# A change to a kernel

A Trainium2 kernel in Tile for eight cores. Each change is traced through the code before it is run; then its result is given, and at the end why.

## The inputs

From the reference program:

~~~python
kernel_name = 'mk_seq_postln_d1_jaxref_r4_426656'
~~~

The reference program's inputs, by name, type and shape, before any split over the cores:

~~~text
L0_attn_x: bfloat16 [4, 512, 512]
L0_attn_Wk: bfloat16 [512, 512]
L0_attn_Wv: bfloat16 [512, 512]
L0_attn_Wo: bfloat16 [512, 512]
L0_attn_ln_gamma: bfloat16 [512]
L0_attn_ln_beta: bfloat16 [512]
L0_ffn_w_gate: bfloat16 [512, 8]
L0_ffn_w_gate_up: bfloat16 [8, 512, 512]
L0_ffn_w_down: bfloat16 [8, 256, 512]
L0_ffn_w_sh_gate_up: bfloat16 [512, 2048]
L0_ffn_w_sh_down: bfloat16 [1024, 512]
~~~

## The kernel

This version passes the check below.

~~~python
import numpy as np
import ml_dtypes
from concourse import mybir, bass
from concourse.libnrt import PhysicalAddress, get_dma_mask_from_physical, logical_to_physical_core_id
BF = mybir.dt.bfloat16
HF = mybir.dt.float16
F32 = mybir.dt.float32
U32 = mybir.dt.uint32
ALU = mybir.AluOpType
ACTF = mybir.ActivationFunctionType
E = mybir.EngineType
ETA = 2.0 / (16 * 32)
EPS = 1e-5
NPRE = 4
WARM = 7
GRP = [list(range(8))]
def input_shard_spec():
    return {"L0_attn_x": (("core_a", "core_b"), "hbm", None)}
def _tables():
    inv = 1.0 / 10000.0 ** (np.arange(0, 32, 2, dtype=np.float32) / 32)
    t = np.arange(512, dtype=np.float32)
    fr = t[:, None] * inv[None, :]
    emb = np.concatenate([fr, fr], -1)
    cos, sin = np.cos(emb), np.sin(emb)
    sin = np.concatenate([-sin[:, :16], sin[:, 16:]], -1)
    cs = np.stack([cos, sin], 1)
    tab = np.zeros((2, 128, 132), np.float16)
    for half in range(2):
        blk = cs[half * 256:(half + 1) * 256].reshape(2, 128, 2, 32).transpose(1, 0, 2, 3)
        tab[half, :, :128] = blk.reshape(128, 128)
        tab[half, :, 128] = half
    return tab
def kernel(tc, ins, outs):
    nc = tc.nc
    x_d = ins["L0_attn_x"][0]
    tab_d = nc.inline_tensor(_tables(), name="ropetab")
    eye = np.eye(128, dtype=np.float32)
    id_d = nc.inline_tensor(eye.astype(ml_dtypes.bfloat16), name="ident")
    idh_d = nc.inline_tensor(eye.astype(np.float16), name="identh")
    SP, ACT, DVE, PE, POOL = nc.sync, nc.scalar, nc.vector, nc.tensor, nc.gpsimd
    with tc.sbuf_pool(name="cst", bufs=1) as cst, tc.sbuf_pool(name="att", bufs=1) as att, \
            tc.sbuf_pool(name="wrk", bufs=2) as wrk, tc.sbuf_pool(name="wts", bufs=1) as wts, \
            tc.psum_pool(name="psA", bufs=1) as psA, \
            tc.manual_schedule(engines={E.PE, E.DVE, E.Activation, E.Pool, E.SP}):
        x_sb = att.tile([128, 2, 512], BF, name="x_sb")
        w_in = {nm: att.tile([128, 4, 512], BF, name=nm) for nm in ("Wk", "Wv", "Wo")}
        ident = cst.tile([128, 128], BF, name="ident_sb")
        ident_h = cst.tile([128, 128], HF, name="ident_h")
        tab = cst.tile([128, 132], HF, name="tab")
        flag = cst.tile([128, 1], F32, name="flag")
        gam = cst.tile([128, 4], BF, name="gam")
        bet = cst.tile([128, 4], BF, name="bet")
        wgate = cst.tile([128, 4, 8], BF, name="wgate")
        SP.dma_start(out=x_sb[:], in_=x_d.rearrange("(t p) d -> p t d", p=128))
        ACT.dma_start(out=ident[:], in_=id_d[:, :])
        def load_w(nm):
            src = ins["L0_attn_" + nm].rearrange("(o p) d -> p o d", p=128)
            SP.dma_start(out=w_in[nm][:, 0:2], in_=src[:, 0:2])
            SP.dma_start(out=w_in[nm][:, 2:4], in_=src[:, 2:4])
        load_w("Wk")
        half = ACT.partition_id() % 2
        ACT.dma_start(out=tab[:], in_=tab_d[bass.ds(half, 1), :, :].rearrange("o p f -> (o p) f"))
        load_w("Wv")
        SP.dma_start(out=ident_h[:], in_=idh_d[:, :])
        load_w("Wo")
        with nc.allow_non_contiguous_dma(reason="tiny"):
            SP.dma_start(out=gam[:], in_=ins["L0_attn_ln_gamma"].rearrange("(k p) -> p k", p=128))
            SP.dma_start(out=bet[:], in_=ins["L0_attn_ln_beta"].rearrange("(k p) -> p k", p=128))
        SP.dma_start(out=wgate[:], in_=ins["L0_ffn_w_gate"].rearrange("(k p) e -> p k e", p=128))
        m1 = flag[:]
        gus, dns, wdma = [], [], []
        sgu_d = ins["L0_ffn_w_sh_gate_up"].rearrange("(k p) (u n f) -> p n k u f", p=128, u=2, n=4)
        sdn_d = ins["L0_ffn_w_sh_down"].rearrange("(n k p) h -> p n k h", p=128, k=2)
        gu_d = ins["L0_ffn_w_gate_up"].rearrange("e (k p) (u f) -> p e k u f", p=128, u=2)
        dn_d = ins["L0_ffn_w_down"].rearrange("e (k p) h -> p e k h", p=128)
        for n in range(12):
            gus.append(wts.tile([128, 4, 2, 256], BF, name=f"gu{n}"))
            dns.append(wts.tile([128, 2, 512], BF, name=f"dn{n}"))
        def load_ffn(n):
            g, d = gus[n], dns[n]
            if n < 4:
                for k in range(4):
                    wdma.append(SP.dma_start(out=g[:, k], in_=sgu_d[:, n, k]))
                wdma.append(SP.dma_start(out=d[:], in_=sdn_d[:, n]))
            else:
                wdma.append(SP.dma_start(out=g[:].rearrange("p k u f -> p k (u f)"), in_=gu_d[:, n - 4].rearrange("p k u f -> p k (u f)")))
                wdma.append(SP.dma_start(out=d[:], in_=dn_d[:, n - 4]))
        for n in range(NPRE):
            load_ffn(n)
        ngx = [att.tile([128, 4, 4, 128], HF, name=f"ngx{t}") for t in range(2)]
        qx = [att.tile([128, 16, 4, 32], HF, name=f"qx{t}") for t in range(2)]
        edx = [att.tile([128, 3, 4, 128], HF, name=f"edx{t}") for t in range(2)]
        e6x = att.tile([128, 4, 128], HF, name="e6x")
        fx = att.tile([128, 4, 128], HF, name="fx")
        ux = att.tile([128, 4, 128], HF, name="ux")
        abx = att.tile([128, 4, 8, 128], HF, name="abx")
        winx = att.tile([128, 4, 128], HF, name="winx")
        n256 = cst.tile([128, 4, 128], HF, name="n256")
        idm = cst.tile([128, 128], HF, name="idm")
        mhalf = cst.tile([128, 1], F32, name="mhalf")
        ones = cst.tile([128, 128], HF, name="ones")
        dum = cst.tile([128, 1], F32, name="dum")
        warm = att.tile([128, 512], BF, name="warm")
        DVE.memset(warm[:], 0.0)
        DVE.memset(dum[:], 0.0)
        ACT.activation(dum[:], dum[:], ACTF.Silu)
        DVE.memset(mhalf[:], -0.5)
        DVE.memset(ngx[0][:], 0.0)
        DVE.memset(ngx[1][:], 0.0)
        POOL.memset(qx[0][:], 0.0)
        POOL.memset(edx[0][:], 0.0)
        POOL.memset(edx[1][:], 0.0)
        POOL.tensor_scalar(n256[:], ident_h[:].unsqueeze(1).to_broadcast([128, 4, 128]), -256.0, None, op0=ALU.mult)
        POOL.memset(qx[1][:], 0.0)
        POOL.memset(e6x[:], 0.0)
        POOL.memset(abx[:, 0:2], 0.0)
        POOL.memset(ones[:], 1.0)
        gam32 = cst.tile([128, 4], F32, name="gam32")
        POOL.tensor_copy(gam32[:], gam[:])
        POOL.tensor_copy(flag[:], tab[:, 128:129])
        betr = cst.tile([128, 4, 128], BF, name="betr")
        POOL.tensor_copy(betr[:], bet[:].unsqueeze(2).to_broadcast([128, 4, 128]))
        iot = cst.tile([128, 8], F32, name="iot")
        POOL.iota(iot[:], pattern=[[1, 8]], base=0, channel_multiplier=0, allow_small_or_imprecise_dtypes=True)
        om = cst.tile([128, 1], F32, name="om")
        POOL.tensor_scalar(om[:], m1, -1.0, 1.0, op0=ALU.mult, op1=ALU.add)
        POOL.tensor_scalar(idm[:], ident_h[:], om[:], None, op0=ALU.mult)
        rc = att.tile([128, 4, 32], F32, name="rc")
        wo_sb = att.tile([128, 4, 32], F32, name="wo_sb")
        got0 = wts.tile([128, 8, 512], BF, name="got0")
        got1 = wts.tile([128, 2, 8, 256], BF, name="got1")
        yo = att.tile([128, 2, 2, 256], BF, name="yo")
        pools = {"s": psA}
        def bank(nm, dt=F32, tag="s"):
            return pools[tag].tile([128, 512], dt, name=nm, tag=tag, bufs=4)
        def copy(eng, out, in_):
            if eng is ACT:
                return ACT.copy(out, in_)
            return eng.tensor_copy(out, in_)
        def g4(ap, k=4):
            return ap.rearrange("p (k i) -> p k i", k=k)
        def apart(insts):
            for n1, i1 in enumerate(insts):
                for i0 in insts[:n1]:
                    if i0.ins.engine != i1.ins.engine:
                        tc.declare_no_dep(i1.ins, i0.ins, reason="different quadrants")
        p = bank("warmp")
        for i in range(WARM):
            PE.matmul(p[:], lhsT=warm[:, 0:128], rhs=warm[:], start=True, stop=True)
        xT = att.tile([128, 4, 256], BF, name="xT")
        for t in range(2):
            p = bank(f"xTp{t}", BF)
            for k in range(4):
                PE.transpose(p[:, k * 128:(k + 1) * 128], x_sb[:, t, k * 128:(k + 1) * 128], ident[:])
            copy(DVE if t == 0 else ACT, xT[:, :, t * 128:(t + 1) * 128], g4(p[:]))
        wT = {nm: att.tile([128, 4, 512], BF, name=nm + "T") for nm in ("Wk", "Wv", "Wo")}
        def w_transpose(nm, o, eng):
            p = bank(f"{nm}p{o}", BF, "s")
            for k in range(4):
                PE.transpose(p[:, k * 128:(k + 1) * 128], w_in[nm][:, o, k * 128:(k + 1) * 128], ident[:])
            copy(eng, wT[nm][:, :, o * 128:(o + 1) * 128], g4(p[:]))
        def proj_part(p, nm, t, o):
            for k in range(4):
                PE.matmul(p[:, o * 128:(o + 1) * 128], lhsT=xT[:, k, t * 128:(t + 1) * 128], rhs=wT[nm][:, k, o * 128:(o + 1) * 128], start=(k == 0), stop=(k == 3))
        def proj(nm, t):
            p = bank(f"{nm}ps{t}")
            for k in range(4):
                PE.matmul(p[:], lhsT=xT[:, k, t * 128:(t + 1) * 128], rhs=wT[nm][:, k, :], start=(k == 0), stop=(k == 3))
            return p
        kv = [att.tile([128, 2, 512], HF, name=f"kv{t}") for t in range(2)]
        kT = [att.tile([128, 4, 128], HF, name=f"kT{t}") for t in range(2)]
        def rope(t, src):
            t1 = wrk.tile([128, 16, 32], HF, name="t1")
            t2 = wrk.tile([128, 16, 2, 16], HF, name="t2")
            cosb = tab[:, t * 64:t * 64 + 32].unsqueeze(1).to_broadcast([128, 16, 32])
            s1 = tab[:, t * 64 + 32:t * 64 + 48].unsqueeze(1).to_broadcast([128, 16, 16])
            s2 = tab[:, t * 64 + 48:t * 64 + 64].unsqueeze(1).to_broadcast([128, 16, 16])
            pv = src.rearrange("p (h a i) -> p h a i", h=16, a=2)
            DVE.tensor_mul(t1[:], src.rearrange("p (h d) -> p h d", h=16), cosb)
            DVE.tensor_mul(t2[:, :, 0], pv[:, :, 1], s1)
            DVE.tensor_mul(t2[:, :, 1], pv[:, :, 0], s2)
            DVE.tensor_add(kv[t][:, 0], t1[:].rearrange("p h d -> p (h d)"), t2[:].rearrange("p h a i -> p (h a i)"))
        def kT_tr(t, eng):
            p = bank(f"kTp{t}", HF)
            for g in range(4):
                PE.transpose(p[:, g * 128:(g + 1) * 128], kv[t][:, 0, g * 128:(g + 1) * 128], ident_h[:])
            copy(eng, kT[t][:], g4(p[:]))
        def gram(t):
            gq = gpool.tile([128, 4, 4, 128], F32, name=f"gq{t}", tag="q")
            for g in range(4):
                for j in range(4):
                    kh = kT[t][32 * j:32 * j + 32, g, :]
                    PE.matmul(gq[:, j, g], lhsT=kh, rhs=kh, start=True, stop=True)
            return gq
        def gram_evac(t, gq, engs):
            ii = []
            for a in range(4):
                blk = (slice(32 * a, 32 * a + 16), slice(None), slice(None), slice(32 * a + 16, 32 * a + 32))
                if engs[a] is DVE:
                    ii.append(DVE.tensor_scalar(ngx[t][blk], gq[blk], ETA, None, op0=ALU.mult))
                else:
                    ii.append(ACT.mul(ngx[t][blk], gq[blk], ETA))
            apart(ii)
        gctx = tc.psum_pool(name="psG", bufs=1)
        gpool = gctx.__enter__()
        w_transpose("Wk", 0, DVE)
        w_transpose("Wk", 1, ACT)
        w_transpose("Wk", 2, DVE)
        kp0 = bank("kp0")
        proj_part(kp0, "Wk", 0, 0)
        w_transpose("Wk", 3, ACT)
        for o in range(1, 4):
            proj_part(kp0, "Wk", 0, o)
        kp1 = proj("Wk", 1)
        rope(0, kp0[:])
        bbx = [att.tile([128, 2, 8, 128], HF, name=f"bbx{i}", tag=("Wk", "WkT")[i]) for i in range(2)]
        POOL.memset(bbx[0][:], 0.0)
        POOL.memset(bbx[1][:], 0.0)
        POOL.memset(abx[:, 2:4], 0.0)
        POOL.memset(winx[:], 0.0)
        kraw = wrk.tile([128, 512], HF, name="kraw", bufs=1)
        ACT.copy(kraw[:], kp1[:])
        w_transpose("Wv", 0, ACT)
        rope(1, kraw[:])
        kT_tr(0, ACT)
        w_transpose("Wv", 1, ACT)
        w_transpose("Wv", 2, ACT)
        gq0 = gram(0)
        w_transpose("Wv", 3, ACT)
        kT_tr(1, DVE)
        vp0 = proj("Wv", 0)
        gram_evac(0, gq0, (DVE, DVE, ACT, ACT))
        ACT.copy(kv[0][:, 1], vp0[:])
        gq1 = gram(1)
        vp1 = proj("Wv", 1)
        gram_evac(1, gq1, (DVE, ACT, DVE, ACT))
        ACT.copy(kv[1][:, 1], vp1[:])
        w_transpose("Wo", 0, ACT)
        gctx.__exit__(None, None, None)
        bctx = tc.psum_pool(name="psB", bufs=1)
        pools["b"] = bctx.__enter__()
        p_sb = [att.tile([128, 512], HF, name=f"p_sb{t}") for t in range(2)]
        r_sb = [att.tile([128, 512], HF, name=f"r_sb{t}") for t in range(2)]
        def pq(t):
            for hh in range(2):
                p = bank(f"pq{t}{hh}")
                for h8 in range(8):
                    h = hh * 8 + h8
                    g, j = divmod(h, 4)
                    PE.matmul(p[:, h8 * 64:(h8 + 1) * 64].rearrange("p (u d) -> p u d", u=2), lhsT=ngx[t][:, j, g, :],
                              rhs=kv[t][:, :, h * 32:(h + 1) * 32], start=True, stop=True)
                pv = p[:].rearrange("p (h u d) -> p h u d", u=2, d=32)
                sl = slice(hh * 256, hh * 256 + 256)
                def hd(ap):
                    return ap[:, sl].rearrange("p (h d) -> p h d", d=32)
                DVE.tensor_sub(hd(p_sb[t]), hd(kv[t][:, 0]), pv[:, :, 0])
                ACT.copy(hd(r_sb[t]), pv[:, :, 1])
        def q_out(t, engs):
            for a in range(4):
                rows = slice(32 * a, 32 * a + 32)
                engs[a].tensor_sub(qx[t][rows, :, a, :], kv[t][rows, 1, :].rearrange("p (h d) -> p h d", d=32), r_sb[t][rows, :].rearrange("p (h d) -> p h d", d=32))
        def a_mats(t):
            aq = pools["b"].tile([128, 4, 4, 128], F32, name=f"aq{t}", tag="q", bufs=1)
            PE.matmul(aq[:, 0].rearrange("p g i -> p (g i)"), lhsT=ident_h[:], rhs=n256[:].rearrange("p g i -> p (g i)"), start=True, stop=False)
            for a in (1, 2, 3, 0):
                rows = slice(32 * a, 32 * a + 32)
                for g in range(4):
                    gs = slice(g * 128, g * 128 + 128)
                    kk, pp = kv[t][rows, 0, gs], p_sb[t][rows, gs]
                    if a == 0:
                        PE.matmul(aq[:, 0, g], lhsT=kk, rhs=pp, start=False, stop=(g == 3))
                    else:
                        PE.matmul(aq[:, a, g], lhsT=pp, rhs=kk, start=True, stop=True)
            return aq
        def scaled(eng, dst, src, c):
            if eng is ACT:
                return ACT.mul(dst, src, c)
            return eng.tensor_scalar(dst, src, c, None, op0=ALU.mult)
        def quads(dst, src, c, engs):
            ii = []
            for j in range(4):
                q = slice(32 * j, 32 * j + 32)
                ii.append(scaled(engs[j], dst[q, ..., q], src[q, ..., q], c))
            apart(ii)
        sa = att.tile([128, 3, 8, 32], HF, name="sa")
        sb = att.tile([128, 4, 8, 32], HF, name="sb")
        bb = att.tile([128, 4, 8, 32], F32, name="bb")
        def a_evac(t, aq, engs, engs0):
            quads(edx[t][:], aq[:, 1:4], -ETA, engs)
            ii = []
            for j in range(4):
                q = slice(32 * j, 32 * j + 32)
                ii.append(scaled(engs0[j], sa[q, 0, t * 4:t * 4 + 4], aq[q, 0, :, q], -ETA))
            apart(ii)
        def b_mats(t):
            p = bank(f"bq{t}")
            for g in range(4):
                for j in range(4):
                    h = g * 4 + j
                    PE.matmul(p[32 * j:32 * j + 32, g * 128:(g + 1) * 128], lhsT=kv[t][:, 0, h * 32:(h + 1) * 32],
                              rhs=qx[t][:, h].rearrange("p a d -> p (a d)"), start=True, stop=True)
            v = p[:].rearrange("p (g a d) -> p a g d", g=4, a=4)
            ACT.mul(sb[:, 0, t * 4:t * 4 + 4], v[:, 0], ETA)
            ACT.mul(bb[:, 1:4, t * 4:t * 4 + 4], v[:, 1:4], ETA)
        def expand(dst, src, engs):
            for j in range(4):
                copy(engs[j], dst[32 * j:32 * j + 32, ..., 32 * j:32 * j + 32], src[32 * j:32 * j + 32])
        pT = att.tile([128, 4, 256], HF, name="pT")
        def pT_tr(t, eng):
            p = bank(f"pTp{t}", HF)
            for g in range(4):
                PE.transpose(p[:, g * 128:(g + 1) * 128], p_sb[t][:, g * 128:(g + 1) * 128], ident_h[:])
            copy(eng, pT[:, :, t * 128:(t + 1) * 128], g4(p[:]))
        V4 = (DVE, DVE, DVE, DVE)
        flat = "p g i -> p (g i)"
        pq(0)
        pq(1)
        aq0 = a_mats(0)
        p6 = bank("aq6")
        for g in range(4):
            gs = slice(g * 128, g * 128 + 128)
            PE.matmul(p6[:, gs], lhsT=kv[1][64:96, 0, gs], rhs=p_sb[1][64:96, gs], start=True, stop=True)
        q_out(0, (DVE, DVE, POOL, POOL))
        a_evac(0, aq0, (DVE, ACT, ACT, ACT), (ACT, ACT, DVE, DVE))
        quads(e6x[:], g4(p6[:]), -ETA, (ACT, ACT, DVE, DVE))
        w_transpose("Wo", 1, ACT)
        aq1 = a_mats(1)
        a_evac(1, aq1, (DVE, DVE, ACT, ACT), (DVE, ACT, ACT, ACT))
        b_mats(0)
        q_out(1, (DVE, DVE, POOL, POOL))
        w_transpose("Wo", 2, ACT)
        pf = bank("fp")
        e67 = edx[1]
        PE.matmul(pf[:], lhsT=ident_h[:], rhs=e67[:, 2].rearrange(flat), start=True, stop=False)
        PE.matmul(pf[:], lhsT=ident_h[:], rhs=e67[:, 1].rearrange(flat), start=False, stop=False)
        for g in range(4):
            PE.matmul(pf[:, g * 128:(g + 1) * 128], lhsT=e6x[:, g, :], rhs=e67[:, 2, g, :], start=False, stop=(g == 3))
        b_mats(1)
        copy(DVE, fx[:], g4(pf[:]))
        bctx.__exit__(None, None, None)
        bctx = tc.psum_pool(name="psZ", bufs=1)
        pools["z"] = bctx.__enter__()
        woG = att.tile([128, 4, 512], HF, name="woG", tag="Wv")
        xsT = att.tile([128, 4, 256], HF, name="xsT")
        xpT = att.tile([128, 4, 128], HF, name="xpT")
        def xT_mm(t):
            p = bank(f"xsp{t}")
            for g in range(4):
                for a in range(4):
                    c0 = t * 128 + a * 32
                    PE.matmul(p[:, g * 128 + a * 32:g * 128 + a * 32 + 32], lhsT=(ident_h[:] if a == 0 else abx[:, a - 1, t * 4 + g, :]),
                              rhs=pT[:, g, c0:c0 + 32], start=True, stop=True)
            return p
        for s in range(1, 4):
            pa = bank(f"cha{s}")
            pb = bank(f"chb{s}")
            na = 8 if s < 3 else 4
            PE.matmul(pa[:, 0:na * 32], lhsT=ident_h[:], rhs=sa[:, s - 1, 0:na].rearrange(flat), start=True, stop=False)
            for i in range(na):
                PE.matmul(pa[:, i * 32:i * 32 + 32], lhsT=edx[i // 4][:, s - 1, i % 4, :], rhs=sa[:, s - 1, i], start=False, stop=(i == na - 1))
            PE.matmul(pb[:, 0:256], lhsT=ident_h[:], rhs=sb[:, s - 1].rearrange(flat), start=True, stop=False)
            for i in range(8):
                PE.matmul(pb[:, i * 32:i * 32 + 32], lhsT=edx[i // 4][:, s - 1, i % 4, :], rhs=sb[:, s - 1, i], start=False, stop=(i == 7))
            if s < 3:
                ACT.copy(sa[:, s], g4(pa[:, 0:256], 8))
            else:
                s4a = att.tile([128, 4, 32], HF, name="s4a")
                ACT.copy(s4a[:], g4(pa[:, 0:128]))
            DVE.tensor_add(sb[:, s], g4(pb[:, 0:256], 8), bb[:, s])
            if s == 1:
                expand(abx[:, 1], sa[:, 1], V4)
                expand(abx[:, 0], sa[:, 0], (POOL,) * 4)
                expand(bbx[0][:, 0], sb[:, 0], (POOL,) * 4)
                w_transpose("Wo", 3, ACT)
                pT_tr(0, DVE)
                expand(bbx[0][:, 1], sb[:, 1], V4)
            if s == 2:
                pu = bank("uup")
                for g in range(4):
                    gs = slice(g * 128, g * 128 + 128)
                    PE.matmul(pu[:, gs], lhsT=abx[:, 1, 4 + g, :], rhs=ident_h[:], start=(g == 0), stop=False)
                for g in range(4):
                    gs = slice(g * 128, g * 128 + 128)
                    PE.matmul(pu[:, gs], lhsT=abx[:, 1, 4 + g, :], rhs=fx[:, g, :], start=False, stop=(g == 3))
                copy(ACT, ux[:], g4(pu[:]))
                pT_tr(1, DVE)
                expand(abx[:, 2], sa[:, 2], V4)
            if s == 3:
                px1 = xT_mm(1)
                expand(bbx[1][:, 0], sb[:, 2], V4)
                copy(ACT, xpT[:], g4(px1[:]))
        p = bank("wout")
        pv = g4(p[:, 0:128])
        for g in range(4):
            PE.matmul(pv[:, g], lhsT=ux[:, g, :], rhs=s4a[:, g], start=True, stop=False)
            PE.matmul(pv[:, g], lhsT=ux[:, g, :], rhs=sb[:, 3, g], start=False, stop=True)
        wout_i = DVE.tensor_add(wo_sb[:], pv, sb[:, 3, 4:8])
        npre = len(wdma)
        for n in range(NPRE, 12):
            load_ffn(n)
        for w in wdma[npre:]:
            tc.add_manual_dep(w.ins, wout_i.ins.name, mybir.DependencyInfo(mybir.DependencyClass.Sync, mybir.DependencyReason.DATA), reason="throttle")
        with tc.collective(replica_groups=GRP, shared_outs=[rc[:], got0[:], got1[:]], sems=4) as cc:
            for arm in tc.SwitchCoreId([E.Pool], n=128):
                base = arm.logical - arm.logical % 8
                peer = PhysicalAddress.from_phys(logical_to_physical_core_id(base + (arm.logical % 8 ^ 1)))
                cc.remote_dma(rc[:], wo_sb[:], remote_sem=cc.sems[0], pid=peer.pnc, routing_id=peer.rid,
                              dma_engine_mask=get_dma_mask_from_physical(arm.pa.phys, peer.phys))
            expand(abx[:, 3, 0:4], s4a[:], V4)
            expand(bbx[1][:, 1, 0:4], sb[:, 3, 0:4], V4)
            zb = [[bank(f"zb{t}{hf}", F32, "z") for hf in range(2)] for t in range(2)]
            def zcol(t, g):
                return zb[t][g // 2][:, (g % 2) * 128:(g % 2) * 128 + 128]
            for t in range(2):
                for hf in range(2):
                    PE.matmul(zb[t][hf][:, 0:256], lhsT=ident_h[:], rhs=r_sb[t][:, hf * 256:(hf + 1) * 256], start=True, stop=False)
            px0 = xT_mm(0)
            copy(ACT, xsT[:, :, 0:128], g4(px0[:]))
            for t in range(2):
                for g in range(4):
                    for a in range(1, 4):
                        PE.matmul(zcol(t, g)[32 * a:32 * a + 32], lhsT=pT[:, g, t * 128 + a * 32:t * 128 + a * 32 + 32],
                                  rhs=bbx[(a - 1) // 2][:, (a - 1) % 2, t * 4 + g, :], start=False, stop=False)
            p = bank("xsp")
            for g in range(4):
                PE.matmul(p[:, g * 128:(g + 1) * 128], lhsT=abx[:, 3, g, :], rhs=xpT[:, g, :], start=True, stop=True)
            copy(ACT, xsT[:, :, 128:256], g4(p[:]))
            for g in range(4):
                PE.matmul(zcol(0, g), lhsT=xsT[:, g, 0:128], rhs=idm[:], start=False, stop=False)
                PE.matmul(zcol(1, g), lhsT=xpT[:, g, :], rhs=bbx[1][:, 1, g, :], start=False, stop=False)
            for g in range(4):
                PE.matmul(zcol(1, g), lhsT=xsT[:, g, 128:256], rhs=idm[:], start=False, stop=False)
            cc.wait_inc(cc.sems[0], 16, acquire=[rc[:]])
            xb = att.tile([128, 2, 512], F32, name="xb", tag="Wo")
            bw = wrk.tile([128, 512], F32, name="bw", bufs=1)
            wsum = wrk.tile([128, 512], F32, name="wsum", bufs=1)
            def wo_scale():
                for k in range(4):
                    DVE.tensor_scalar(woG[:, k], wT["Wo"][:, k], gam32[:, k:k + 1], None, op0=ALU.mult)
            def beta_row():
                p = bank("bw")
                for k in range(4):
                    PE.matmul(p[:], lhsT=betr[:, k, :], rhs=wT["Wo"][:, k, :], start=(k == 0), stop=(k == 3))
                copy(ACT, bw[:], p[:])
                for t in range(2):
                    POOL.tensor_add(xb[:, t], x_sb[:, t], bw[:])
            def sum_row():
                p = bank("wsum")
                for k in range(4):
                    PE.matmul(p[:], lhsT=ones[:], rhs=woG[:, k, :], start=(k == 0), stop=(k == 3))
                copy(ACT, wsum[:], p[:])
            wo_scale()
            for q_, eng in enumerate((DVE, ACT, DVE, ACT)):
                q = slice(32 * q_, 32 * q_ + 32)
                if eng is ACT:
                    ACT.mul(winx[q, :, q], rc[q], m1[q])
                else:
                    DVE.tensor_scalar(winx[q, :, q], rc[q], m1[q], None, op0=ALU.mult)
            zT = att.tile([128, 4, 256], HF, name="zT")
            x2h = att.tile([128, 2, 512], HF, name="x2h")
            x2T = att.tile([128, 4, 256], HF, name="x2T")
            cbx = att.tile([128, 2, 8, 128], BF, name="cbx", tag="WvT")
            res = [{}, {}]
            def z_mm(t):
                for g in range(4):
                    PE.matmul(zcol(t, g), lhsT=xsT[:, g, t * 128:(t + 1) * 128], rhs=winx[:, g, :], start=False, stop=(g % 2 == 1))
            def stats_a(src, nm):
                stt = wrk.tile([128, 6], F32, name=nm + "st")
                mv = wrk.tile([128, 2], F32, name=nm + "mv")
                DVE.bn_stats(stt[:], src)
                DVE.bn_aggr(mv[:], stt[:])
                return mv
            def stats_b(mv, nm):
                rs = wrk.tile([128, 1], F32, name=nm + "rs")
                DVE.tensor_scalar(rs[:], mv[:, 1:2], EPS, None, op0=ALU.add)
                POOL.tensor_tensor(rs[:], rs[:], mhalf[:], op=ALU.pow)
                return rs
            def z_out(t):
                z16 = wrk.tile([128, 512], HF, name="z16")
                for hf in range(2):
                    copy((DVE, ACT)[hf], z16[:, hf * 256:(hf + 1) * 256], zb[t][hf][:, 0:256])
                p = bank(f"zTp{t}", HF)
                for k in range(4):
                    PE.transpose(p[:, k * 128:(k + 1) * 128], z16[:, k * 128:(k + 1) * 128], ident_h[:])
                copy(ACT, zT[:, :, t * 128:(t + 1) * 128], g4(p[:]))
                res[t]["z16"] = z16
            def z_stats(t):
                res[t]["zmv"] = mv = stats_a(res[t]["z16"][:], "z")
                res[t]["zrs"] = stats_b(mv, "z")
            def z_bias(t):
                nmr = wrk.tile([128, 1], F32, name="nmr")
                DVE.tensor_scalar(nmr[:], res[t]["zmv"][:, 0:1], res[t]["zrs"][:], -1.0, op0=ALU.mult, op1=ALU.mult)
                DVE.scalar_tensor_tensor(xb[:, t], wsum[:], nmr[:], xb[:, t], op0=ALU.mult, op1=ALU.add)
            def wo_mm(t):
                p = bank(f"wops{t}")
                for k in range(4):
                    PE.matmul(p[:], lhsT=zT[:, k, t * 128:(t + 1) * 128], rhs=woG[:, k, :], start=(k == 0), stop=(k == 3))
                hs = wrk.tile([128, 512], F32, name="hs")
                DVE.scalar_tensor_tensor(hs[:], p[:], res[t]["zrs"][:], xb[:, t], op0=ALU.mult, op1=ALU.add)
                mv = stats_a(hs[:], "h")
                rs = stats_b(mv, "h")
                res[t]["h"] = (hs, mv, rs)
            def x2_out(t):
                hs, mv, rs = res[t]["h"]
                DVE.tensor_scalar(x2h[:, t], hs[:], mv[:, 0:1], rs[:], op0=ALU.subtract, op1=ALU.mult)
            def x2_tr(t):
                p = bank(f"x2Tp{t}", HF)
                for k in range(4):
                    PE.transpose(p[:, k * 128:(k + 1) * 128], x2h[:, t, k * 128:(k + 1) * 128], ident_h[:])
                copy(ACT, x2T[:, :, t * 128:(t + 1) * 128], g4(p[:]))
            def router_a(t):
                p = bank(f"lg{t}")
                for k in range(4):
                    PE.matmul(p[:, 0:8], lhsT=x2T[:, k, t * 128:(t + 1) * 128], rhs=wgate[:, k, :], start=(k == 0), stop=(k == 3))
                lg = wrk.tile([128, 8], F32, name="lg")
                DVE.tensor_copy(lg[:], p[:, 0:8])
                m8 = wrk.tile([128, 8], F32, name="m8")
                i8 = wrk.tile([128, 8], U32, name="i8")
                DVE.max(m8[:], lg[:])
                DVE.max_index(i8[:], m8[:], lg[:])
                if8 = wrk.tile([128, 2], F32, name="if8")
                dl = wrk.tile([128, 1], F32, name="dl")
                DVE.tensor_sub(dl[:], m8[:, 1:2], m8[:, 0:1])
                th = wrk.tile([128, 1], F32, name="th")
                ACT.activation(th[:], dl[:], ACTF.Tanh, scale=0.5)
                DVE.tensor_copy(if8[:], i8[:, 0:2])
                res[t]["r"] = (th, if8)
            def router_b(t):
                th, if8 = res[t]["r"]
                w12 = wrk.tile([128, 2], F32, name="w12")
                DVE.tensor_scalar(w12[:, 0:1], th[:], -0.5, 0.5, op0=ALU.mult, op1=ALU.add)
                DVE.tensor_scalar(w12[:, 1:2], th[:], 0.5, 0.5, op0=ALU.mult, op1=ALU.add)
                c1 = wrk.tile([128, 8], F32, name="c1")
                c2 = wrk.tile([128, 8], F32, name="c2")
                cb = wrk.tile([128, 8], BF, name="cb")
                DVE.tensor_scalar(c1[:], iot[:], if8[:, 0:1], w12[:, 0:1], op0=ALU.is_equal, op1=ALU.mult)
                DVE.tensor_scalar(c2[:], iot[:], if8[:, 1:2], w12[:, 1:2], op0=ALU.is_equal, op1=ALU.mult)
                DVE.tensor_add(cb[:], c1[:], c2[:])
                crep = wrk.tile([128, 8, 128], BF, name="crep", bufs=1)
                DVE.tensor_copy(crep[:], cb[:].unsqueeze(2).to_broadcast([128, 8, 128]))
                res[t]["crep"] = crep
            def router_c(t):
                crep = res[t]["crep"]
                for e4 in range(2):
                    p = bank(f"cbp{t}{e4}")
                    for e in range(4):
                        PE.matmul(p[:, e * 128:(e + 1) * 128], lhsT=crep[:, e4 * 4 + e, :], rhs=ident[:], start=True, stop=True)
                    ACT.copy(cbx[:, t, e4 * 4:e4 * 4 + 4].rearrange("p e i -> p (e i)"), p[:])
            z_mm(0)
            z_mm(1)
            z_out(0)
            beta_row()
            sum_row()
            z_stats(0)
            z_out(1)
            z_bias(0)
            wo_mm(0)
            z_stats(1)
            x2_out(0)
            z_bias(1)
            x2_tr(0)
            wo_mm(1)
            acc = [bank(f"acc{t}", F32, "z")[:] for t in range(2)]
            def gate_up(t, n):
                pv = bank("gup")[:].rearrange("p (u f i) -> p u f i", u=2, f=2)
                for u in range(2):
                    for f in range(2):
                        for k in range(4):
                            PE.matmul(pv[:, u, f], lhsT=gus[n][:, k, u, f * 128:(f + 1) * 128], rhs=x2T[:, k, t * 128:(t + 1) * 128], start=(k == 0), stop=(k == 3))
                sl = wrk.tile([128, 2, 128], BF, name="sl")
                a = wrk.tile([128, 2, 128], BF, name="ac")
                ACT.activation(sl[:], pv[:, 0], ACTF.Silu)
                DVE.tensor_mul(a[:], pv[:, 1], sl[:])
                if n >= 4:
                    a2 = wrk.tile([128, 2, 128], BF, name="ac2")
                    DVE.tensor_mul(a2[:], a[:], cbx[:, t, n - 4, :].unsqueeze(1).to_broadcast([128, 2, 128]))
                    a = a2
                return a
            def resid(t):
                PE.matmul(acc[t], lhsT=ident_h[:], rhs=x2h[:, t], start=True, stop=False)
            def down(t, n, a):
                for k in range(2):
                    PE.matmul(acc[t], lhsT=a[:, k, :], rhs=dns[n][:, k, :], start=False, stop=(n == 11 and k == 1))
            def finish_a(t):
                res[t]["ymv"] = mv = stats_a(acc[t], "y")
                res[t]["yrs"] = stats_b(mv, "y")
            def finish_b(t):
                mv, rs = res[t]["ymv"], res[t]["yrs"]
                halves = [(slice(0, 256), yo[:, t, 0]), (slice(256, 512), yo[:, t, 1])] if t else [(slice(0, 512), yo[:, t].rearrange("p h i -> p (h i)"))]
                for sl, dst in halves:
                    DVE.tensor_scalar(dst, acc[t][:, sl], mv[:, 0:1], rs[:], op0=ALU.subtract, op1=ALU.mult)
                for arm in tc.SwitchCoreId([E.Pool], n=128):
                    base = arm.logical - arm.logical % 8
                    r = arm.logical % 8
                    r0 = PhysicalAddress.from_phys(logical_to_physical_core_id(base))
                    for h, (sl, src) in enumerate(halves):
                        cc.remote_dma(got1[:, h, r] if t else got0[:, r], src, remote_sem=cc.sems[1 + t + h], pid=r0.pnc, routing_id=r0.rid,
                                      dma_engine_mask=get_dma_mask_from_physical(arm.pa.phys, r0.phys))
                    if r == 0:
                        for h in range(len(halves)):
                            cc.wait_inc(cc.sems[1 + t + h], 4 * 16 + 4 * 8, acquire=[got1[:, h] if t else got0[:]])
            steps = [(t, n) for t in range(2) for n in range(12)]
            acts = {}
            for i, (t, n) in enumerate(steps):
                acts[t, n] = gate_up(t, n)
                if i == 0:
                    x2_out(1)
                    router_a(0)
                elif i == 1:
                    x2_tr(1)
                    router_b(0)
                elif i == 2:
                    router_c(0)
                    router_a(1)
                elif i == 3:
                    router_b(1)
                elif i == 5:
                    router_c(1)
                if n == 0:
                    resid(t)
                if i:
                    down(*steps[i - 1], acts.pop(steps[i - 1]))
                if (t, n) == (1, 0):
                    finish_a(0)
                if (t, n) == (1, 1):
                    finish_b(0)
            down(1, 11, acts[1, 11])
            finish_a(1)
            finish_b(1)
        bctx.__exit__(None, None, None)
        of = outs[0].rearrange("b s d -> (b s) d").rearrange("(r t p) d -> p t r d", r=8, t=2)
        pieces = [(of[:, 0], got0[:])] + [(of[:, 1, :, h * 256:(h + 1) * 256], got1[:, h]) for h in range(2)]
        for o_ap, g_ap in pieces:
            for arm in tc.SwitchCoreId([E.SP], n=128):
                if arm.logical % 8 == 0:
                    SP.dma_start(out=o_ap, in_=g_ap)
~~~

## The check

Each version is built for the chip and then run in the instruction-level simulator with its race detector on. The run must end, and the outputs must be finite and agree with the reference within bounds. A version can fail by a data race, a semaphore race, a deadlock, NaN or inf, wrong values, a read of memory that it has not written, or a refusal by the build. The simulator fills memory that was never written with NaN and refuses most reads of bytes that still belong to an earlier tile. Tile gives a tile its slot at its first write; tiles of one tag take their slots in the order in which the code first writes them, while other ready work may be reordered; a deadlock over slots is found when the kernel is built. The race detector takes semaphore waits and drains, with what follows from them, as order. Queue order serves between TensorE's matmuls and transposes, except in the row-tile case below; on another engine it does not order a compute instruction's write after an earlier compute instruction's read, whatever the distance. It also counts as data races, when nothing orders them, two engines on one PSUM bank and 32-partition quadrant, reads included; two matmuls from different row tiles of one tiling mode into one bank and quadrant; and two Pool instructions in which different Q7 cores both read or both write the same 16 partitions, the cores being counted from each operand's start partition. A wait on an engine's compute instruction covers its earlier compute instructions. Most reads of SBUF or PSUM bytes last written under another tensor's name are refused, padding included.

## Change 1, to the kernel above

~~~diff
--- before.py
+++ after.py
@@ -13,6 +13,7 @@
 EPS = 1e-5
 NPRE = 4
 WARM = 7
+FILL = 6
 GRP = [list(range(8))]
 def input_shard_spec():
     return {"L0_attn_x": (("core_a", "core_b"), "hbm", None)}
@@ -107,14 +108,14 @@
         DVE.memset(mhalf[:], -0.5)
         DVE.memset(ngx[0][:], 0.0)
         DVE.memset(ngx[1][:], 0.0)
-        POOL.memset(qx[0][:], 0.0)
+        DVE.memset(qx[0][:], 0.0)
         POOL.memset(edx[0][:], 0.0)
         POOL.memset(edx[1][:], 0.0)
         POOL.tensor_scalar(n256[:], ident_h[:].unsqueeze(1).to_broadcast([128, 4, 128]), -256.0, None, op0=ALU.mult)
         POOL.memset(qx[1][:], 0.0)
         POOL.memset(e6x[:], 0.0)
         POOL.memset(abx[:, 0:2], 0.0)
-        POOL.memset(ones[:], 1.0)
+        POOL.memset(ones[:], 1.0 / 512)
         gam32 = cst.tile([128, 4], F32, name="gam32")
         POOL.tensor_copy(gam32[:], gam[:])
         POOL.tensor_copy(flag[:], tab[:, 128:129])
@@ -216,8 +217,6 @@
         bbx = [att.tile([128, 2, 8, 128], HF, name=f"bbx{i}", tag=("Wk", "WkT")[i]) for i in range(2)]
         POOL.memset(bbx[0][:], 0.0)
         POOL.memset(bbx[1][:], 0.0)
-        POOL.memset(abx[:, 2:4], 0.0)
-        POOL.memset(winx[:], 0.0)
         kraw = wrk.tile([128, 512], HF, name="kraw", bufs=1)
         ACT.copy(kraw[:], kp1[:])
         w_transpose("Wv", 0, ACT)
@@ -321,14 +320,17 @@
             gs = slice(g * 128, g * 128 + 128)
             PE.matmul(p6[:, gs], lhsT=kv[1][64:96, 0, gs], rhs=p_sb[1][64:96, gs], start=True, stop=True)
         q_out(0, (DVE, DVE, POOL, POOL))
+        POOL.memset(abx[:, 2:4], 0.0)
+        POOL.memset(winx[:], 0.0)
         a_evac(0, aq0, (DVE, ACT, ACT, ACT), (ACT, ACT, DVE, DVE))
-        quads(e6x[:], g4(p6[:]), -ETA, (ACT, ACT, DVE, DVE))
+        quads(e6x[:], g4(p6[:]), -ETA, (DVE, DVE, DVE, DVE))
         w_transpose("Wo", 1, ACT)
         aq1 = a_mats(1)
         a_evac(1, aq1, (DVE, DVE, ACT, ACT), (DVE, ACT, ACT, ACT))
+        w_transpose("Wo", 2, ACT)
         b_mats(0)
-        q_out(1, (DVE, DVE, POOL, POOL))
-        w_transpose("Wo", 2, ACT)
+        q_out(1, (DVE, DVE, DVE, DVE))
+        w_transpose("Wo", 3, ACT)
         pf = bank("fp")
         e67 = edx[1]
         PE.matmul(pf[:], lhsT=ident_h[:], rhs=e67[:, 2].rearrange(flat), start=True, stop=False)
@@ -336,11 +338,30 @@
         for g in range(4):
             PE.matmul(pf[:, g * 128:(g + 1) * 128], lhsT=e6x[:, g, :], rhs=e67[:, 2, g, :], start=False, stop=(g == 3))
         b_mats(1)
-        copy(DVE, fx[:], g4(pf[:]))
+        woG = att.tile([128, 4, 512], HF, name="woG", tag="Wv")
+        for k in range(4):
+            DVE.tensor_scalar(woG[:, k], wT["Wo"][:, k], gam32[:, k:k + 1], None, op0=ALU.mult)
+        copy(ACT, fx[:], g4(pf[:]))
         bctx.__exit__(None, None, None)
         bctx = tc.psum_pool(name="psZ", bufs=1)
         pools["z"] = bctx.__enter__()
-        woG = att.tile([128, 4, 512], HF, name="woG", tag="Wv")
+        xb = att.tile([128, 2, 512], F32, name="xb", tag="Wo")
+        bw = wrk.tile([128, 512], F32, name="bw", bufs=1)
+        wom = wrk.tile([128, 512], HF, name="wom", bufs=1)
+        def beta_row():
+            p = bank("bw", F32, "z")
+            for k in range(4):
+                PE.matmul(p[:], lhsT=betr[:, k, :], rhs=wT["Wo"][:, k, :], start=(k == 0), stop=(k == 3))
+            copy(ACT, bw[:], p[:])
+        def mean_row():
+            p = bank("wmean", F32, "z")
+            for k in range(4):
+                PE.matmul(p[:], lhsT=ones[:], rhs=woG[:, k, :], start=(k == 0), stop=(k == 3))
+            copy(ACT, wom[:], p[:])
+        def fill(n):
+            p = bank("fill")
+            for _ in range(n):
+                PE.matmul(p[:, 0:256], lhsT=warm[:, 0:128], rhs=warm[:, 0:256], start=True, stop=True)
         xsT = att.tile([128, 4, 256], HF, name="xsT")
         xpT = att.tile([128, 4, 128], HF, name="xpT")
         def xT_mm(t):
@@ -371,8 +392,8 @@
                 expand(abx[:, 1], sa[:, 1], V4)
                 expand(abx[:, 0], sa[:, 0], (POOL,) * 4)
                 expand(bbx[0][:, 0], sb[:, 0], (POOL,) * 4)
-                w_transpose("Wo", 3, ACT)
-                pT_tr(0, DVE)
+                pT_tr(0, ACT)
+                pT_tr(1, ACT)
                 expand(bbx[0][:, 1], sb[:, 1], V4)
             if s == 2:
                 pu = bank("uup")
@@ -383,12 +404,14 @@
                     gs = slice(g * 128, g * 128 + 128)
                     PE.matmul(pu[:, gs], lhsT=abx[:, 1, 4 + g, :], rhs=fx[:, g, :], start=False, stop=(g == 3))
                 copy(ACT, ux[:], g4(pu[:]))
-                pT_tr(1, DVE)
                 expand(abx[:, 2], sa[:, 2], V4)
+                beta_row()
             if s == 3:
                 px1 = xT_mm(1)
                 expand(bbx[1][:, 0], sb[:, 2], V4)
                 copy(ACT, xpT[:], g4(px1[:]))
+                for t in range(2):
+                    POOL.tensor_add(xb[:, t], x_sb[:, t], bw[:])
         p = bank("wout")
         pv = g4(p[:, 0:128])
         for g in range(4):
@@ -431,25 +454,8 @@
             for g in range(4):
                 PE.matmul(zcol(1, g), lhsT=xsT[:, g, 128:256], rhs=idm[:], start=False, stop=False)
             cc.wait_inc(cc.sems[0], 16, acquire=[rc[:]])
-            xb = att.tile([128, 2, 512], F32, name="xb", tag="Wo")
-            bw = wrk.tile([128, 512], F32, name="bw", bufs=1)
-            wsum = wrk.tile([128, 512], F32, name="wsum", bufs=1)
-            def wo_scale():
-                for k in range(4):
-                    DVE.tensor_scalar(woG[:, k], wT["Wo"][:, k], gam32[:, k:k + 1], None, op0=ALU.mult)
-            def beta_row():
-                p = bank("bw")
-                for k in range(4):
-                    PE.matmul(p[:], lhsT=betr[:, k, :], rhs=wT["Wo"][:, k, :], start=(k == 0), stop=(k == 3))
-                copy(ACT, bw[:], p[:])
-                for t in range(2):
-                    POOL.tensor_add(xb[:, t], x_sb[:, t], bw[:])
-            def sum_row():
-                p = bank("wsum")
-                for k in range(4):
-                    PE.matmul(p[:], lhsT=ones[:], rhs=woG[:, k, :], start=(k == 0), stop=(k == 3))
-                copy(ACT, wsum[:], p[:])
-            wo_scale()
+            mean_row()
+            DVE.tensor_sub(woG[:], woG[:], wom[:].unsqueeze(1).to_broadcast([128, 4, 512]))
             for q_, eng in enumerate((DVE, ACT, DVE, ACT)):
                 q = slice(32 * q_, 32 * q_ + 32)
                 if eng is ACT:
@@ -475,39 +481,39 @@
                 DVE.tensor_scalar(rs[:], mv[:, 1:2], EPS, None, op0=ALU.add)
                 POOL.tensor_tensor(rs[:], rs[:], mhalf[:], op=ALU.pow)
                 return rs
+            def halves_T(t, src, dst, nm):
+                ps = [bank(f"{nm}{t}{hf}", HF) for hf in range(2)]
+                for k in range(4):
+                    PE.transpose(ps[k // 2][:, (k % 2) * 128:(k % 2) * 128 + 128], src[:, k * 128:(k + 1) * 128], ident_h[:])
+                for hf in range(2):
+                    copy((ACT, DVE)[hf], dst[:, hf * 2:hf * 2 + 2, t * 128:(t + 1) * 128], g4(ps[hf][:, 0:256], 2))
             def z_out(t):
                 z16 = wrk.tile([128, 512], HF, name="z16")
                 for hf in range(2):
                     copy((DVE, ACT)[hf], z16[:, hf * 256:(hf + 1) * 256], zb[t][hf][:, 0:256])
-                p = bank(f"zTp{t}", HF)
-                for k in range(4):
-                    PE.transpose(p[:, k * 128:(k + 1) * 128], z16[:, k * 128:(k + 1) * 128], ident_h[:])
-                copy(ACT, zT[:, :, t * 128:(t + 1) * 128], g4(p[:]))
                 res[t]["z16"] = z16
             def z_stats(t):
-                res[t]["zmv"] = mv = stats_a(res[t]["z16"][:], "z")
+                mv = stats_a(res[t]["z16"][:], "z")
                 res[t]["zrs"] = stats_b(mv, "z")
-            def z_bias(t):
-                nmr = wrk.tile([128, 1], F32, name="nmr")
-                DVE.tensor_scalar(nmr[:], res[t]["zmv"][:, 0:1], res[t]["zrs"][:], -1.0, op0=ALU.mult, op1=ALU.mult)
-                DVE.scalar_tensor_tensor(xb[:, t], wsum[:], nmr[:], xb[:, t], op0=ALU.mult, op1=ALU.add)
+            def z_T(t):
+                halves_T(t, res[t]["z16"], zT, "zTp")
             def wo_mm(t):
                 p = bank(f"wops{t}")
                 for k in range(4):
                     PE.matmul(p[:], lhsT=zT[:, k, t * 128:(t + 1) * 128], rhs=woG[:, k, :], start=(k == 0), stop=(k == 3))
+                res[t]["wops"] = p
+            def hs_out(t):
                 hs = wrk.tile([128, 512], F32, name="hs")
-                DVE.scalar_tensor_tensor(hs[:], p[:], res[t]["zrs"][:], xb[:, t], op0=ALU.mult, op1=ALU.add)
-                mv = stats_a(hs[:], "h")
-                rs = stats_b(mv, "h")
-                res[t]["h"] = (hs, mv, rs)
+                DVE.scalar_tensor_tensor(hs[:], res[t]["wops"][:], res[t]["zrs"][:], xb[:, t], op0=ALU.mult, op1=ALU.add)
+                res[t]["hs"] = hs
+            def hs_stats(t):
+                mv = stats_a(res[t]["hs"][:], "h")
+                res[t]["h"] = (res[t]["hs"], mv, stats_b(mv, "h"))
             def x2_out(t):
                 hs, mv, rs = res[t]["h"]
                 DVE.tensor_scalar(x2h[:, t], hs[:], mv[:, 0:1], rs[:], op0=ALU.subtract, op1=ALU.mult)
             def x2_tr(t):
-                p = bank(f"x2Tp{t}", HF)
-                for k in range(4):
-                    PE.transpose(p[:, k * 128:(k + 1) * 128], x2h[:, t, k * 128:(k + 1) * 128], ident_h[:])
-                copy(ACT, x2T[:, :, t * 128:(t + 1) * 128], g4(p[:]))
+                halves_T(t, x2h[:, t], x2T, "x2Tp")
             def router_a(t):
                 p = bank(f"lg{t}")
                 for k in range(4):
@@ -549,17 +555,20 @@
             z_mm(0)
             z_mm(1)
             z_out(0)
-            beta_row()
-            sum_row()
+            z_T(0)
             z_stats(0)
             z_out(1)
-            z_bias(0)
             wo_mm(0)
+            z_T(1)
             z_stats(1)
+            hs_out(0)
+            hs_stats(0)
+            wo_mm(1)
+            hs_out(1)
             x2_out(0)
-            z_bias(1)
+            fill(FILL)
             x2_tr(0)
-            wo_mm(1)
+            hs_stats(1)
             acc = [bank(f"acc{t}", F32, "z")[:] for t in range(2)]
             def gate_up(t, n):
                 pv = bank("gup")[:].rearrange("p (u f i) -> p u f i", u=2, f=2)
~~~

### Trace

1. Hunks, in order.
 - `FILL = 6` is a constant.
 - The `qx[0]` memset moves from POOL to DVE, and `ones` becomes 1/512.
 - The memsets of `abx[:, 2:4]` and `winx` move down, behind `q_out(0, ...)`.
 - `e6x` quads go all to DVE, `q_out(1)` goes all to DVE, and the Wo transposes 2 and 3 move earlier (psA tag `s`).
 - `woG` (tag `Wv`) is allocated and scaled before `psZ` opens, and `fx` is copied by ACT.
 - `xb` (tag `Wo`), `bw` and `wom` are allocated earlier. `beta_row`, `mean_row` take PSUM banks of tag `z`; `fill` takes one of tag `s`.
 - `pT_tr(0)` and `pT_tr(1)` both run at s == 1 through ACT. `beta_row()` runs at s == 2, and the `xb` additions at s == 3.
 - After `cc.wait_inc(cc.sems[0], ...)`, `mean_row()` and one `DVE.tensor_sub` on `woG` replace the old helpers.
 - The tail splits transposes into two banks, drops `z_bias`, and reorders the calls.

2. Early memsets. `DVE.memset(qx[0][:], 0.0)` precedes `q_out(0)`, whose DVE and POOL writes overlap it; these are tracked write-after-write pairs, and Tile makes the semaphores. `abx[:, 2:4]` is first used later, by `expand(abx[:, 2], sa[:, 2], V4)` at s == 2, and `abx[:, 3]` after that. `winx` is filled by ACT and DVE after the exchange. Every byte has its zero before its first read. The `tensor_scalar` for `n256` and the rest of POOL's start are unaltered.

3. Do the all-DVE quads break the bank rule? `quads(e6x[:], g4(p6[:]), ...)` has one engine on p6 after the matmuls, so `apart` declares nothing. This is simpler than before.

4. Does `woG` take the `Wv` slot too early? `w_in["Wv"]` is last read by `w_transpose("Wv", 3, ACT)`, long before. `woG` reads `wT["Wo"]`, whose four column blocks are written by Wo transposes 0 to 3, all now printed before it. `gam32` comes from POOL at the start. `xb` takes the `Wo` slot at s == 3, after `w_transpose("Wo", 3, ACT)`. Both hold.

5. Arithmetic of the mean. `ones` = 1/512 as lhsT gives each output partition the column mean of `woG` over its 512 rows. Subtracting that row from `woG` makes z @ woG equal to (z − mean z) @ woG, since sum_i z_i·m = 512·mean(z)·m. This replaces `z_bias`. 1/512 is exact in fp16. `wom[:].unsqueeze(1).to_broadcast([128, 4, 512])` matches the shape of `woG`. Values hold.

6. SBUF space: `wsum` (2 KiB) leaves, `wom` (1 KiB) comes, and `nmr` goes. Nothing grows.

7. Tag `s`, four slots, in the tail: zTp00, zTp01, wops0, zTp10, then zTp11 and wops1 on the slots of zTp00 (freed by an ACT copy) and zTp01 (DVE copy), and fill, x2Tp00 and x2Tp01 on the slots of zTp10, zTp11 and wops0 as these come free. `hs_out(0)` precedes `fill` in the code and needs only wops0, `zrs` and `xb`. No cycle here. The fill bank is never read, and `warm` was set at the start.

8. Tag `z`, pool `psZ`, also `bufs=4` through `bank`. First writes in code order:
 - `bw` (s == 2), slot 0, released by `copy(ACT, bw[:], p[:])`;
 - `zb00`, `zb01`, `zb10` in slots 1, 2, 3;
 - `zb11` in slot 0 once `bw` has been copied;
 - `wmean`, in `mean_row()` after `cc.wait_inc`;
 - `acc0` and `acc1` in `resid`.
 The sixth tile, `wmean`, needs a slot while zb00, zb01, zb10 and zb11 are all open. Could extra banks exist? `psA` has four slots of one 2 KiB bank and `psZ` four, which is the eight banks a partition has.

9. When is a zb released? Its last reader is `copy((DVE, ACT)[hf], z16[...], zb[t][hf][:, 0:256])` in `z_out(t)`. The last writer before that is `z_mm(t)`: `PE.matmul(zcol(t, g), ... rhs=winx[:, g, :], start=False, ...)`. Both are written after `mean_row()`. The kernel runs under `tc.manual_schedule(engines={E.PE, E.DVE, E.Activation, E.Pool, E.SP})`, which names all five engines, so code order is taken as each queue's order.
 - PE: the four `wmean` matmuls stand before `z_mm(0)`. They wait for the release of zb00.
 - The release waits for the DVE copy in `z_out(0)`, which waits for `z_mm(0)`, which stands behind the `wmean` matmuls on PE.
 This is a closed loop on PE alone.

10. Is there a second loop, or a way out? On DVE, `DVE.tensor_sub(woG[:], ...)` needs `wom`, which ACT copies from `wmean`; the DVE `winx` fills and the zb00 copy follow that subtraction. On ACT, `copy(ACT, wom[:], p[:])` stands before the `ACT.mul` fills of `winx` that `z_mm` reads. So the loop closes through DVE and ACT as well. If ready work could be moved freely, `z_mm`, the `winx` fills and the zb copies carry no data dependence on `wmean`, and the loop could open. That would have to be done on three queues that the `manual_schedule` line lists.

11. Does the old code have the same shape? There the row sums used tag `s`, `bank("wsum")`, whose four slots turn over freely at that place, and tag `z` held only zb ×4 followed by acc ×2, which are first written after `z_out`. The fifth holder in tag `z` is new. `beta_row`'s own use is harmless: at s == 2 no zb is yet written.

12. Remaining places. `POOL.tensor_add(xb[:, t], x_sb[:, t], bw[:])` is all SBUF, so legal for POOL, and `bw` is written at s == 2. `pT_tr(1, ACT)` at s == 1 needs `p_sb[1]`, written by `pq(1)`. `hs_out` reads one PSUM input, `wops`. Nothing else fails.

13. Weighing: values, space and memory all close. The one fault is the `wmean` bank asked for in a full tag `z` ahead, on PE, of the matmuls that lead to the first release. With queues held to code order it is certain and is met when slots are assigned. The forecast is a slot deadlock found at build.

Verdict before the run: it deadlocks (chance of passing: 5 in 100).

### Result

The version deadlocked.

~~~text
concourse.bass_interp.DeadlockException: Deadlock detected!
Tile wmean_993 (needed by I-994, InstMatmult from kernel.py::359) is waiting for a slot of tag 'z' of pool 'psZ' (bufs=4); all of that tag's slots are held by zb00_924, zb01_925, zb10_926, zb11_927.
If the tiles on a line above must be live at the same time, raise bufs= for their tag or give some of them another tag.
Core 0, ins I-995, InstMatmult from kernel.py::359 deadlocked waiting for instruction I-994, InstMatmult from kernel.py::359 to start in instruction I-995
Core 0, ins I-996, InstMatmult from kernel.py::359 deadlocked waiting for instruction I-995, InstMatmult from kernel.py::359 to start in instruction I-996
Core 0, ins I-998, InstTensorCopy from kernel.py::139 deadlocked waiting for instruction I-997, InstMatmult from kernel.py::359 to complete in instruction I-998
Core 0, ins I-999, InstTensorTensor from kernel.py::458 deadlocked waiting for instruction I-997, InstMatmult from kernel.py::359 to complete in instruction I-999
Core 0, ins I-999, InstTensorTensor from kernel.py::458 deadlocked waiting for instruction I-994, InstMatmult from kernel.py::359 to complete in instruction I-999
Core 0, ins I-999, InstTensorTensor from kernel.py::458 deadlocked waiting for instruction I-998, InstTensorCopy from kernel.py::139 to complete in instruction I-999
Core 0, ins I-1000, InstTensorScalarPtr from kernel.py::464 deadlocked waiting for instruction I-999, Inst
~~~

## Trying a fix

Step 9 found this loop, and step 10 its second path: wmean_993, needed by I-994, wants a slot of tag 'z' while zb00_924, zb01_925, zb10_926 and zb11_927 hold all four. The bank must come from tag 's', where the old row sum stood and slots turn over.

~~~diff
--- before.py
+++ after.py
@@ -355,5 +355,5 @@
             copy(ACT, bw[:], p[:])
         def mean_row():
-            p = bank("wmean", F32, "z")
+            p = bank("wmean")
             for k in range(4):
                 PE.matmul(p[:], lhsT=ones[:], rhs=woG[:, k, :], start=(k == 0), stop=(k == 3))
~~~

In tag 's' the four tiles before wmean are xsp1, wout, xsp0 and xsp, whose readers all stand before mean_row and need nothing after it. ACT copies wmean out before zTp00 and its followers. PSUM stays at eight banks, since psA already has four. The new risk is one more turn of tag 's' in the tail. A race among the moved Pool instructions, hidden by the build stop, could still show, but no printed line makes one likely. Chance of passing: 85 in 100.

The patched version passed the check.

The run confirms that `wmean` in tag 's' closes the fault and that no second one shows; the patched version was not run on a chip. The patch cures the fault for the check, adds no order through tag 'z', and gives up only the change's choice of tag for `wmean`. "The bank must come from tag 's'" is too strong: a 'z' slot taken and released before the zb banks need all four would serve.

## Why change 1 failed

A tile takes a free slot of its tag at its first write, and under this `manual_schedule` the matmuls of `z_mm` do not overtake those of `mean_row()`. The first half is given with the check; the second is borne out by the message. Before the change the row sum drew on tag 's', and nothing but the zb tiles asked tag 'z' for a bank between the first zb write and the copies in `z_out`.

On a chip. The build stops while the instructions are being ordered, so no program exists and nothing reaches a chip.

The trace in hindsight. The forecast was right, and by the real cause. Steps 8 and 9 decided it.

Two statements are false. Step 2 says "the rest of POOL's start are unaltered": besides the `qx[0]` memset that left POOL, the `ones` value became 1/512, as step 1 itself listed. Step 9 says "a closed loop on PE alone": the release passes through the copies in `z_out`, DVE for zb00, so the loop crosses PE and DVE.

Step 9 took `manual_schedule` to mean code order, from its argument list only; step 10 left reordering open. The message settles that for this build, since the scheduler found no way past `wmean`. The trace named no second fault, and the patched version showed none.

To carry over. Where a tile of a tag is first written, count the tag's tiles still open against its `bufs`. If they fill it, at least one must be released without waiting for that write or for anything that the schedule holds behind it.
